# A change to a kernel

A Trainium2 kernel in raw Bass. Each change is traced through the code before it is run; then its result is given, and at the end why.

## The inputs

From the reference program:

~~~python
kernel_name = 'mk_conv_attn_hybrid_d4_conv_nhwc96_r4_de6c17'
~~~

The reference program's inputs, by name, type and shape:

~~~text
x: float32 [32, 56, 56, 24]
L0_conv_ln1_g: float32 [24]
L0_conv_ln1_b: float32 [24]
L0_conv_wq: float32 [24, 24]
L0_conv_wk: float32 [24, 24]
L0_conv_wv: float32 [24, 24]
L0_conv_wo: float32 [24, 24]
L0_conv_bo: float32 [24]
L0_conv_w1: float32 [24, 96]
L0_conv_b1: float32 [96]
L0_conv_w2: float32 [96, 24]
L0_conv_b2: float32 [24]
L0_conv_ln2_g: float32 [24]
L0_conv_ln2_b: float32 [24]
L1_conv_ln_w: float32 [24]
L1_conv_ln_b: float32 [24]
L1_conv_w_in: float32 [24, 96]
L1_conv_b_in: float32 [96]
L1_conv_conv_w: float32 [3, 3, 48, 24]
L1_conv_conv_b: float32 [24]
L2_attn_w1: float32 [48, 24]
L2_attn_bn1_gamma: float32 [48]
L2_attn_bn1_beta: float32 [48]
L2_attn_bn1_mean: float32 [48]
L2_attn_bn1_var: float32 [48]
L2_attn_r: float32 [48, 48]
L2_attn_i: float32 [48, 48]
L2_attn_rb: float32 [48]
L2_attn_ib: float32 [48]
L2_attn_w2: float32 [24, 48]
L2_attn_bn2_gamma: float32 [24]
L2_attn_bn2_beta: float32 [24]
L2_attn_bn2_mean: float32 [24]
L2_attn_bn2_var: float32 [24]
L2_ffn_W1: float32 [96, 24]
L2_ffn_b1: float32 [96]
L2_ffn_W2: float32 [24, 96]
L2_ffn_b2: float32 [24]
L3_attn_w1: float32 [48, 24]
L3_attn_bn1_gamma: float32 [48]
L3_attn_bn1_beta: float32 [48]
L3_attn_bn1_mean: float32 [48]
L3_attn_bn1_var: float32 [48]
L3_attn_r: float32 [48, 48]
L3_attn_i: float32 [48, 48]
L3_attn_rb: float32 [48]
L3_attn_ib: float32 [48]
L3_attn_w2: float32 [24, 48]
L3_attn_bn2_gamma: float32 [24]
L3_attn_bn2_beta: float32 [24]
L3_attn_bn2_mean: float32 [24]
L3_attn_bn2_var: float32 [24]
L3_ffn_W1: float32 [96, 24]
L3_ffn_b1: float32 [96]
L3_ffn_W2: float32 [24, 96]
L3_ffn_b2: float32 [24]
~~~

## The kernel

This version passes the check below. Parts that the changes do not touch are left out, as marked.

~~~python
import numpy as np
from contextlib import ExitStack
import concourse.bass as bass
from concourse import mybir
from concourse.alu_op_type import AluOpType as ALU
F32 = mybir.dt.float32
F16 = mybir.dt.float16
F8 = mybir.dt.float8e5
ACT = mybir.ActivationFunctionType
AX = mybir.AxisListType
B, HW, C = 32, 56, 24
NTOK = HW * HW
QI = 4
NQ = B // QI
RW = 32
WS, SHIFT, NH, DH = 7, 3, 3, 8
L = WS * WS
NW = HW // WS
TW = NW * L
HID = 96
HC = HID // RW
CI = 48
TR = 8
TT = TR * HW
# ... lines 25 to 30 stand in the diff
VW = DH + 1
PADL = 64
STEPS = NW * NW // 2
SIDE = PADL + L
HEADS_OF = [(0, 1), (2, 0), (1, 2)]
PADW = HW + 2
KEEP = [("center", 128), ("variance", 128), ("hmask", 3), ("wo", 128),
        ("bo", 1), ("b2", 1), ("cb", 1), ("f3", 2 * HW)]
NBN = 2 * (QI * CI + 2 * RW + 1)
RAW = [("d1", 128), ("d2", 128), ("wq", 128), ("wk", 128), ("wv", 3 * QI * 2 * VW), ("w1", HC * 128),
# ... lines 41 to 45 left out
       ("f1", 2 * HW), ("R0", PAIR), ("R1", PAIR), ("E0", 8 * PAIR), ("E1", 8 * PAIR)]
def offsets(table):
    at, out = 0, {}
# ... lines 49 to 65 left out
    at = GROUP_AT[g] + CR[g] * c
# ... lines 67 to 114 left out
def user_before(bank, k):
    same = [j for j in range(0 if k >= 0 else -NW, k) if bank(j) == bank(k)]
    return same[-1] if same else None
MLP_ORDER = [0, NW - 1] + list(range(1, NW - 1))
def rows_needed(i):
    rows = {(h - SHIFT) % HW // WS for h in range(TR * i, TR * i + TR)}
    return max(MLP_ORDER.index(w) for w in rows) + 1
def score_bank(k):
    return 2 if k < AHEAD and k % 2 else 0
def query_bank(u):
    return 6 if u else 5
def key_bank(u):
# ... lines 127 to 148 stand in the diff
    return n - scalar_fills(n)
FILLS = 2 * LAYER_STEPS
SC_FILLS, VE_FILLS = scalar_fills(FILLS), vector_fills(FILLS)
CHUNK = 6
def build_kernel(nc, x, keep, raw, g2, g4, out, nq=NQ):
    ctx = ExitStack()
    with ctx:
        def sb(name, shape, dt=F32):
            return ctx.enter_context(nc.sbuf_tensor(name, shape, dt))
# ... lines 158 to 170 stand in the diff
        sq = sb("sq", [128, 2, TT])
        lv = sb("lv", [128, 2, TT])
        rs = sb("rs", [128, 2, TT])
        wq = sb("wq", [128, 128])
        wk = sb("wk", [128, 128])
        wv = sb("wv", [128, 2, 2 * C])
        ident = sb("ident", [128, 128])
        spread = sb("spread", [128, 128])
        w1 = sb("w1", [128, HID])
        w2 = sb("w2", [HID, RW])
        wconv = sb("wconv", [128, 9, RW])
        mix1 = sb("mix1", [128, 2, QI * CI])
        mix2 = sb("mix2", [YR, 2, 2 * RW])
        ffn1 = sb("ffn1", [128, 2, HC, 128], F8)
        ffn2 = sb("ffn2", [128, 2, HC, 128], F8)
# ... lines 186 to 194 stand in the diff
        def K(name):
            at, n = KEEP_AT[name]
            return keep_sb[:, at:at + n]
        def R(name):
            at, n = RAW_AT[name]
            return area_h[:, at:at + n]
        xhc = xh[:, :].rearrange("p (w h) -> p w h", h=64)
        def part(area, at, *shape):
            n = int(np.prod(shape))
            v = area[:, at:at + n]
# ... lines 205 to 209 left out
        at = 0
        km, at = part(area_h, at, 2, NW, NH * L)
        qk, at = part(area_h, NTOK, 5, NW, PADL)
# ... lines 213 to 219 stand in the diff
        osb, at = part(area_y, 0, 2, TW)
        osn, at = part(area_y, at, 2, TW)
        lns, at = part(area_y, at, TW)
        rec, at = part(area_y, at, TW)
        assert at <= NTOK
        ring = area_z.rearrange("p (b u n) -> p b u n", b=2, n=NH * PADL)
        def value_blocks(b, jj):
            base = ring[64 * jj:64 * jj + L, b, :, 32 * jj:32 * jj + 1]
            return bass.AP(base.tensor, base.offset,
                           [*base.ap[0:1], [NH * PADL, 2 * NW], [PADL + DH, NH], [1, DH]])
        hid, _ = part(area_y, 0, 4, 2, TW)
        pad = area_t[:, 0:PADW * PADW].rearrange("p (h w) -> p h w", w=PADW)
        yc, at = [None, None], 0
        for g in range(GROUPS):
            yc[g], at = part(area_y, at, QI, CW[g])
# ... lines 235 to 246 stand in the diff
        at += HC * TT
        r16 = area_t[:, at:at + HC * TT // 2].bitcast(F16).rearrange("p (m n) -> p m n", m=HC)
        at += HC * TT // 2
        hq8 = area_t[:, at:at + HC * TT // 2].bitcast(F8).rearrange("p (b m n) -> p b m n", b=2, m=HC)
        at += HC * TT // 2
        o16 = area_t[:, at:at + TT].bitcast(F16).rearrange("p (b n) -> p b n", b=2)
        at += TT
        p16 = area_t[:, at:at + TT // 2].bitcast(F16)
        assert at + TT // 2 <= HW * PAIR
        loaded, tables_loaded = sem("weights_loaded"), sem("transform_tables_loaded")
        x_loaded, w2_loaded = sem("x_loaded"), sem("down_weights_loaded")
        stored = sem("quad_stored")
        su_pe, su_ve, su_sc = sem("setup_product"), sem("setup_vector"), sem("setup_root")
        centered, squared, var_made, logged, root, normed = (
            sem("centered"), sem("squared"), sem("variance_made"), sem("variance_logged"),
            sem("inverse_deviation"), sem("tile_normed"))
        q_made, k_made, v_made = sem("q_made"), sem("k_made"), sem("v_made")
        q_kept, k_kept, v_kept = sem("q_kept"), sem("k_kept"), sem("v_kept")
        q_masked, k_masked = sem("q_masked_by_head"), sem("k_masked_by_head")
        scored, maxed = sem("scores_made"), sem("row_max")
        max_turned, max_kept, max_rows = sem("max_turned"), sem("turned_max_kept"), sem("max_rows_written")
        cross, exped, weighed = sem("turned_scores_made"), sem("probs_ready"), sem("values_weighed")
# ... lines 269 to 275 stand in the diff
            sem("border_zeroed"), sem("conv_made"), sem("conv_negative_exp"), sem("conv_log"),
            sem("conv_sigmoid"), sem("silu_done"), sem("silu_at_its_image"), sem("conv_added"))
        terms_loaded, table_made, table_stored = (
# ... lines 279 to 284 stand in the diff
        f_up, f_half, f_relu, f_hid, f_down, f_out, f_bias, ffn_added = (
            sem("ffn_up"), sem("ffn_up_half"), sem("ffn_relu"), sem("ffn_hidden"), sem("ffn_down"),
            sem("ffn_down_half"), sem("ffn_biased"), sem("ffn_added"))
        passed_pe, passed_ve, passed_gp = sem("pe_passed"), sem("vector_passed"), sem("gpsimd_passed")
# ... lines 289 to 291 left out
        def _(sp):
            sp.dma_start(keep_sb[:, :], keep).then_inc(loaded, 16)
            sp.dma_start(area_h[:, 0:RAW_LOADED], raw[:, 0:RAW_LOADED]).then_inc(loaded, 16)
            sp.sem_inc(stored, 1)
            def load(q):
                sp.dma_start(xw[:, :], x[bass.ds(q, 1), :, :].rearrange("a p n -> (a p) n")
                             ).then_inc(x_loaded, 16)
            def store(q):
                for a, b in ((0, NT - 1), (NT - 1, NT)):
                    sp.wait_ge(ffn_added, q * 2 * NT + NT + b)
                    for j in range(QI):
                        sp.dma_start(out[bass.ds(q, 1), C * j:C * j + C, TT * a:TT * b].rearrange("a p n -> (a p) n"),
                                     xs[RW * j:RW * j + C, TT * a:TT * b]).then_inc(stored, 16)
            load(0)
            at = RAW_AT["m28"][0]
            sp.dma_start(m29[1:128, :], raw[0:127, at:at + QI * CI]).then_inc(m29_loaded, 16)
            sp.dma_start(m29[0:1, :], raw[127:128, at:at + QI * CI]).then_inc(m29_loaded, 16)
            at = RAW_AT["mix2_0"][0]
            for to, n, frm in ((0, CI, 0), (CI, 64 - CI, PAIR), (64, CI, CI)):
                sp.dma_start(down[to:to + n, :, :],
                             raw[frm:frm + n, at:at + 4 * RW].rearrange("p (l n) -> p l n", l=2)
                             ).then_inc(down_loaded, 16)
            for to, n, frm in ((0, HW, 0), (HW + 1, 64 - HW - 1, HW + 1), (64, HW, 0)):
                for u in range(2):
                    a, b = HW * u + frm, HW * u + frm + n
                    at = RAW_AT["f1"][0]
                    sp.dma_start(turns[to:to + n, u, :], raw[a:b, at:at + 2 * HW]).then_inc(terms_loaded, 16)
                    for l in range(2):
                        at = RAW_AT[f"R{l}"][0]
                        sp.dma_start(terms[to:to + n, l, u, :], raw[a:b, at:at + CI]).then_inc(terms_loaded, 16)
            for to in (HW, 64 + HW):
                for u in range(2):
                    sp.dma_start(turns[to:to + 1, u, :], g2[HW + u:HW + u + 1, 0, :]).then_inc(terms_loaded, 16)
                    for l in range(2):
                        at = RAW_AT[f"E{l}"][0] + PAIR * u
                        sp.dma_start(terms[to:to + 1, l, u, :], raw[0:1, at:at + CI]).then_inc(terms_loaded, 16)
            at = RAW_AT["w2"][0]
            for m in range(HC):
                sp.dma_start(w2[RW * m:RW * m + RW, :], raw[0:RW, at + 128 * m:at + 128 * m + RW]
# ... lines 331 to 341 stand in the diff
            def write_max_rows(q):
                for t in range(NW):
                    sp.wait_ge(max_kept, q * NW + t + 1)
                    sp.wait_ge(q_masked, q * NW + t + 1)
                    for j in range(QI):
                        g, jj = j // 2, j % 2
                        sp.dma_start(
                            qm[RW * j + 28:RW * j + 29, t % 3, :, :].rearrange("p w (h n) -> p (w h) n", n=L),
                            mxt[NW * NH * g:NW * NH * g + NW * NH, t % 2, PADL * jj:PADL * jj + L]
                        ).then_inc(max_rows, 16)
            def tables(q, between):
                if q == 0:
                    sp.wait_ge(max_rows, NW * 64)
                    load_transforms()
                sp.wait_ge(attended, q * NW + NW)
                sp.wait_ge(table_stored, 2 * CI // CHUNK * 16)
# ... lines 358 to 364 stand in the diff
                tables(q, lambda: load(q + 1))
                store(q)
            write_max_rows(nq - 1)
            tables(nq - 1, lambda: sp.sem_inc(x_loaded, 16))
            store(nq - 1)
            sp.wait_ge(stored, 1 + 32 * QI * nq)
# ... lines 371 to 378 stand in the diff
                    r = slice(64 * jj, 64 * jj + L)
                    for h, c in ((0, 24), (1, 25), (2, 26), (0, 27)):
                        o = PADL * h + RW * jj + c
# ... lines 382 to 387 stand in the diff
            gp.affine_select(ident[:, :], area_y[:, 0:128], [[-1, 128]], ALU.is_equal, 0.0,
                             base=0, channel_multiplier=1)
            gp.affine_select(spread[:, :].rearrange("p (j h d) -> p j h d", j=QI, h=RW // DH),
                             area_y[:, 0:128].rearrange("p (j h d) -> p j h d", j=QI, h=RW // DH),
                             [[-RW, QI], [-1, RW // DH], [0, DH]], ALU.is_equal, 0.0,
# ... lines 393 to 401 stand in the diff
                if n >= 1:
                    gp.wait_ge(table_stored, 16 * n)
                for u in range(2):
                    gp.tensor_tensor(
                        piece[:, u, :, :], terms[:, l, u, c0:c0 + CHUNK].unsqueeze(2).broadcast_to(whole),
                        turns[:, u, :].unsqueeze(1).broadcast_to(whole), ALU.mult).then_inc(table_made, 1)
                gp.wait_ge(table_made, 3 * n + 2)
                gp.tensor_tensor(piece[:, 0, :, :], piece[:, 0, :, :], piece[:, 1, :, :], ALU.add
                                 ).then_inc(table_made, 1)
                gp.wait_ge(table_made, 3 * n + 3)
                gp.dma_start(f1_all[l, :, 2 * HW * c0:2 * HW * (c0 + CHUNK)].rearrange("p (s n) -> p s n", n=2 * HW),
                             piece[:, 0, :, :]).then_inc(table_stored, 16)
            def input_pads():
# ... lines 415 to 426 stand in the diff
                gp.memset(pad[:, 0:1, :], 0.0)
                gp.memset(pad[:, HW + 1:HW + 2, :], 0.0)
                gp.memset(pad[:, 1:HW + 1, 0:1], 0.0)
# ... lines 430 to 433 left out
                for n_row, i in enumerate(MLP_ORDER):
                    gp.wait_ge(mlp_added, q * NW + n_row + 1)
                    gp.sem_inc(passed_gp, 1)
                    top = WS - SHIFT
                    rows = ((0, WS, WS * i + SHIFT),) if i < NW - 1 else (
# ... lines 439 to 441 left out
                    for a0, a1, h in rows:
                        for w0, we, b0, b1, c in cols:
                            n = (we - w0) * (b1 - b0)
                            ins = gp.tensor_copy(
                                ov[:, h:h + a1 - a0, c:c + n].rearrange("p h (w b) -> p h w b", b=b1 - b0),
# ... lines 447 to 463 stand in the diff
                at = h1[0:121, 0:1, 4 * j:4 * j + 1]
# ... lines 465 to 483 stand in the diff
            act.activation(R("var"), R("var"), ACT.Sqrt).then_inc(su_sc, 1)
            def square(q, which, i):
                k = LN_AT[which, i]
# ... lines 487 to 593 left out
            def mixer(q, l):
                for st in range(ST_FFN):
                    for j in range(ST_STEPS[st]):
                        n = step_of(l, st, j)
                        if on_scalar(n):
                            act.wait_ge(filled, q * FILLS + n + 1)
                            dst, src = mixer_move(st, j, n)
                            act.activation(dst, src, ACT.Relu if st in (ST_H, ST_F2) else ACT.Copy
                                           ).then_inc(sc_kept, 1)
            def ffn(q, l):
                for s in range(FFN_SLOTS):
# ... lines 605 to 617 left out
                    if 0 <= s - 1 < NT:
                        k = l * NT + s - 1
                        for m in range(HC):
# ... lines 621 to 623 left out
                            act.activation(a16[:, (s - 1) % 2, m, :], ps[:, 4 + m, 0:TT], ACT.Copy
# ... lines 625 to 633 left out
            for q in range(nq):
                window_attention(q)
                mlp(q)
                conv(q)
                for l in range(2):
                    mixer(q, l)
# ... lines 640 to 646 stand in the diff
                ve.wait_ge(su_ve, n_su[0])
            ve.wait_ge(loaded, 32)
            su(ve.tensor_scalar(R("var"), R("var"), EPS, None, ALU.add))
            ve.wait_ge(su_sc, 1)
            su(ve.reciprocal(R("var"), R("var")))
            su(ve.tensor_tensor(R("gamma"), R("gamma"), R("var"), ALU.mult))
            su(ve.tensor_tensor(R("mean"), R("mean"), R("gamma"), ALU.mult))
            su(ve.tensor_tensor(R("beta"), R("beta"), R("mean"), ALU.subtract))
            ve.wait_ge(down_loaded, 48)
            for l in range(2):
                a, b = l * QI * CI, (l + 1) * QI * CI
                su(ve.tensor_tensor(R("mean")[:, a:b], R("m28"), R("beta")[:, a:b], ALU.mult))
                su(ve.tensor_tensor(R("var")[:, a:b], R(f"mix1_{l}"), R("gamma")[:, a:b], ALU.mult))
                su(ve.tensor_tensor(mix1[:, l, :], R("var")[:, a:b], R("mean")[:, a:b], ALU.add))
                a = 2 * QI * CI + l * 2 * RW
                su(ve.tensor_tensor(mix2[:, l, :], down[0:YR, l, :],
                                    R("gamma")[0:YR, a:a + 2 * RW], ALU.mult))
# ... lines 664 to 696 left out
            def scale(q, which, i, o, **kw):
# ... lines 698 to 703 left out
                if kw:
                    ve.sem_inc(passed_ve, 1)
                ve.tensor_tensor(o, a, b, ALU.mult, **kw).then_inc(normed, 1)
# ... lines 707 to 713 left out
            def window_attention(q):
                for n in range(-8, STEPS + 5):
                    t, dw = n // 4, n % 4
                    k = n + AHEAD
                    if 0 <= k < STEPS:
# ... lines 719 to 722 left out
                        ve.tensor_reduce(
                            mx[0:SIDE, u % 2, :].rearrange("p (g c r) -> p g c r", g=2, c=4)[:, :, k % 4],
                            ps[0:SIDE, score_bank(k):score_bank(k) + 2, 0:6 * L].rearrange(
                                "p g (r n) -> p g r n", n=L),
                            AX.X, ALU.max).then_inc(maxed, 1)
                    if dw == 0 and 0 <= t - 2 < NW:
                        sl = slice(TW * (t - 2), TW * (t - 1))
                        ve.wait_ge(projected, q * NW + t - 1)
                        ve.scalar_tensor_tensor(xw[:, sl], ps[:, 5, 0:TW], K("bo"), xw[:, sl],
                                                ALU.add, ALU.add).then_inc(attended, 1)
                    if dw == 0 and 0 <= t - 3 < NW:
                        scale_windows(q, LN_WIN2, t - 3)
                    if dw == 1 and t + 2 < NW:
# ... lines 736 to 739 left out
                        ve.tensor_tensor(
                            km[:, u % 2, :, :].rearrange("p w (h n) -> p w h n", n=L),
                            ks[:, u % 3, :, 0:L].unsqueeze(2).broadcast_to([128, NW, NH, L]),
                            K("hmask").unsqueeze(1).unsqueeze(3).broadcast_to([128, NW, NH, L]),
                            ALU.mult).then_inc(k_masked, 1)
                    if dw == 2 and 0 <= t + 1 < NW:
# ... lines 746 to 752 stand in the diff
                            ins = ve.tensor_copy(
                                value_blocks(u % 2, jj),
                                ps[64 * jj:64 * jj + L, 7, 0:NW * 2 * C].rearrange(
                                    "p (u h d) -> p u h d", h=NH, d=DH))
                        ins.then_inc(v_kept, 1)
                    if dw == 3 and t + 2 < NW:
# ... lines 759 to 762 left out
                        ve.tensor_tensor(
                            qm[:, u % 3, :, :].rearrange("p w (h n) -> p w h n", n=L),
                            qs[:, u % 2, :, 0:L].unsqueeze(2).broadcast_to([128, NW, NH, L]),
                            K("hmask").unsqueeze(1).unsqueeze(3).broadcast_to([128, NW, NH, L]),
                            ALU.mult).then_inc(q_masked, 1)
                    if dw == 2 and 0 <= t - 1 < NW:
# ... lines 769 to 771 left out
                        ve.tensor_tensor(osn[:, (t - 1) % 2, :], osb[:, (t - 1) % 2, :], rec, ALU.mult
                                         ).then_inc(out_normed, 1)
            def mlp(q):
                for i in range(NW):
# ... lines 776 to 778 left out
                    ve.scalar_tensor_tensor(xw[:, sl], ps[:, down_bank(i), 0:TW], K("b2"), xw[:, sl],
                                            ALU.add, ALU.add).then_inc(mlp_added, 1)
            def conv(q):
                for i in range(NT):
                    scale_conv(q, i)
                for g in range(GROUPS):
                    for p in range(2):
# ... lines 786 to 788 left out
                        ve.scalar_tensor_tensor(o, ps[:, 4 * g + 2 * p:4 * g + 2 * p + 2, 0:CW[g]], K("cb"), o,
                                                ALU.add, ALU.mult).then_inc(silued, 1)
                    for c in range(CHUNKS):
                        sl = chunk_rows(g, c)
                        ve.wait_ge(conv_moved, (q * GROUPS + g) * CHUNKS + c + 1)
                        ve.tensor_tensor(xs[:, sl], xs[:, sl], ps[:, 4 * g + c, 0:CW[g]], ALU.add
# ... lines 795 to 799 left out
            def mixer(q, l):
                for st in range(ST_FFN):
                    for j in range(ST_STEPS[st]):
# ... lines 803 to 810 stand in the diff
                            ins.then_inc(ve_kept, 1)
            def ffn(q, l):
                o = l * (HC + 1)
                for s in range(FFN_SLOTS):
                    if s < NT:
                        n = step_of(l, ST_FFN, s)
                        ve.wait_ge(filled, q * FILLS + n + 1)
                        sl = slice(TT * s, TT * s + TT)
                        ve.scalar_tensor_tensor(xs[:, sl], ps[:, 7, 0:TT], bn_bias[:, l:l + 1],
                                                xs[:, sl], ALU.add, ALU.add).then_inc(ve_kept, 1)
                    if 0 <= s - 1 < NT:
                        scale(q, LN_FFN(l), s - 1, xq8[:, TT * (s - 1):TT * s], saturate=False)
# ... lines 823 to 826 left out
                    if 0 <= s - 2 < NT:
# ... lines 828 to 831 left out
                        ve.tensor_scalar(p16, o16[:, s % 2, :], fb[:, o + HC:o + HC + 1], None,
                                         ALU.add).then_inc(f_bias, 1)
                        ve.wait_ge(f_bias, q * 2 * NT + k + 1)
                        sl = slice(TT * (s - 2), TT * (s - 1))
                        ve.tensor_tensor(xs[:, sl], xs[:, sl], p16, ALU.add).then_inc(ffn_added, 1)
                    if 0 <= s - 1 < NT:
                        b, k = (s - 1) % 2, l * NT + s - 1
                        for m in range(HC):
# ... lines 840 to 842 left out
                            ve.tensor_scalar(r16[:, m, :], a16[:, b, m, :], fb[:, o + m:o + m + 1],
                                             0.0, ALU.add, ALU.max).then_inc(f_relu, 1)
                        ve.wait_ge(f_relu, (q * 2 * NT + k + 1) * HC)
                        if k >= 2:
                            ve.wait_ge(f_down, q * 2 * NT + k - 1)
                        ve.sem_inc(passed_ve, 1)
# ... lines 849 to 854 stand in the diff
                mlp(q)
                conv(q)
                for l in range(2):
# ... lines 858 to 860 left out
        def _(pe):
            def mm(o, a, b, start=True, stop=True):
                return pe.matmul(o, a, b, start=start, stop=stop)
            pe.wait_ge(loaded, 32)
            mm(ps[:, 0, 0:128], R("d1"), R("wq")).then_inc(su_pe, 1)
            mm(ps[:, 0, 128:256], R("d1"), R("wk")).then_inc(su_pe, 1)
            mm(ps[:, 0, 256:256 + 3 * QI * 2 * VW], R("d1"), R("wv")).then_inc(su_pe, 1)
            mm(ps[:, 1, 0:HC * 128], R("d2"), R("w1")).then_inc(su_pe, 1)
            mm(ps[0:CI, 1, HC * 128:HC * 128 + RW], R("win")[0:RW, :], R("d3")[0:RW, :]).then_inc(su_pe, 1)
            def conv_weights():
                pe.wait_ge(su_ve, N_WIN)
                mm(ps[:, 0, 0:9 * RW], R("d1")[0:CI, :], R("conv")[0:CI, :]).then_inc(su_pe, 1)
            def keep_busy(bank, n):
# ... lines 874 to 892 left out
            def norm(q, which):
# ... lines 894 to 901 left out
                pe.wait_ge(pads_ready, 3)
            def first_keys(q):
                xt = xh[:, 0:TW]
                mm(ps[:, key_bank(0), 0:TW], wk[:, :], xt).then_inc(k_made, 1)
                mm(ps[:, query_bank(0), 0:TW], wq[:, :], xt).then_inc(q_made, 1)
            def window_attention(q):
                def quadrants(bank, still, moving, w, dst):
                    for j in range(QI):
                        g, jj = j // 2, j % 2
                        r = slice(RW * j, RW * j + RW)
                        ins = mm(ps[PADL * jj:PADL * jj + PADL, bank + g, dst:dst + NH * L],
# ... lines 913 to 919 stand in the diff
                    t, dw = n // 4, n % 4
                    k = n + AHEAD
                    if 0 <= k < STEPS:
# ... lines 923 to 930 left out
                        pe.sem_inc(passed_pe, 1)
                        for i in range(2):
                            ins = quadrants(score_bank(k), qs[:, u % 2], km[:, u % 2], 2 * (k % 4) + i, NH * L * i)
                        ins.then_inc(scored, 1)
                    if 0 <= n < STEPS:
# ... lines 936 to 941 left out
                        pe.sem_inc(passed_pe, 1)
# ... lines 943 to 962 left out
                    if dw == 0 and 1 <= t + 2 < NW:
# ... lines 964 to 969 left out
                        mm(ps[:, 7, 0:TW], wk[:, :], xt).then_inc(k_made, 1)
# ... lines 971 to 974 left out
                        mm(ps[:, 6, 0:TW], wq[:, :], xt).then_inc(q_made, 1)
                    if dw == 1 and 0 <= t - 1 < NW:
# ... lines 977 to 979 left out
                        mm(ps[:, 5, 0:TW], spread[:, :], osb[:, (t - 1) % 2, :]).then_inc(sum_spread, 1)
# ... lines 981 to 992 left out
                    if dw == 3 and 0 <= t - 1 < NW:
                        pe.wait_ge(out_normed, q * NW + t)
                        mm(ps[:, 5, 0:TW], K("wo"), osn[:, (t - 1) % 2, :]).then_inc(projected, 1)
# ... lines 996 to 1004 left out
            def mlp(q):
                pe.wait_ge(w2_loaded, 16 * HC)
                for i in range(NW + 1):
                    if i < NW:
# ... lines 1009 to 1014 left out
                        for p in range(2):
# ... lines 1016 to 1018 left out
                            pe.sem_inc(passed_pe, 1)
# ... lines 1020 to 1024 left out
                    if i >= 1:
# ... lines 1026 to 1029 left out
                        pe.sem_inc(passed_pe, 1)
# ... lines 1031 to 1034 left out
            def conv(q):
# ... lines 1036 to 1038 left out
                def tap(g, n):
                    dy, dx = n // 3, n % 3
                    pe.sem_inc(passed_pe, 1)
# ... lines 1042 to 1048 left out
                def move(g):
                    pe.wait_ge(silued, (q * GROUPS + g + 1) * 2)
                    pe.sem_inc(passed_pe, 1)
# ... lines 1052 to 1097 left out
                move(1)
                for i in range(1, NT):
                    variance_mix(i)
                    if i + 2 < NT:
# ... lines 1102 to 1112 stand in the diff
                    pe.wait_ge(ve_kept, q * VE_FILLS + vector_fills(n))
                f3 = K("f3").rearrange("p (r n) -> p r n", r=2)
                keep_busy(5, 2)
                pe.wait_ge(normed, ln_count(q, LN_AT[LN_MIX(l), NT - 1]))
                pe.wait_ge(extra, q * 2 + l + 1)
                for j in range(ST_STEPS[ST_H]):
                    n = step_of(l, ST_H, j)
                    bank_free(n)
                    pe.sem_inc(passed_pe, 1)
                    for i in range(4):
                        w = 4 * j + i
                        for g in range(2):
                            r = slice(64 * g, 64 * g + 64)
                            ins = mm(ps[r, bank_of(n), PAIR * i:PAIR * i + PAIR],
                                     xhc[r, w, :], mix1[r, l, PAIR * g:PAIR * g + PAIR])
# ... lines 1128 to 1187 stand in the diff
                    if s < NT:
                        if s >= 3:
                            pe.wait_ge(f_out, q * 2 * NT + l * NT + s - 2)
                        elif s >= 1:
                            pe.wait_ge(ve_kept, q * VE_FILLS + vector_fills(step_of(l, ST_FFN, s)))
# ... lines 1193 to 1200 stand in the diff
                        pe.wait_ge(f_half, (q + 1) * 2 * NT * HC)
                        first_keys(q + 1)
                    if 0 <= s - 1 < NT:
# ... lines 1204 to 1208 left out
                    if 0 <= s - 2 < NT:
                        i = s - 2
                        k = q * 2 * NT + l * NT + i
                        if s < NT:
                            pe.wait_ge(ve_kept, q * VE_FILLS + vector_fills(step_of(l, ST_FFN, s) + 1))
# ... lines 1214 to 1216 left out
                        pe.sem_inc(passed_pe, 1)
                        for m in range(HC):
                            ins = mm(ps[:, 7, 0:TT], ffn2[:, l, m, :], hq8[:, i % 2, m, :],
                                     start=m == 0, stop=m == HC - 1)
                        ins.then_inc(f_down, 1)
                    if 0 <= s - 1 < NT:
# ... lines 1223 to 1227 left out
                        for m in range(HC):
                            if i >= 1:
                                pe.wait_ge(f_half, (k - 1) * HC + m + 1)
                            pe.sem_inc(passed_pe, 1)
                            mm(ps[:, 4 + m, 0:TT], ffn1[:, l, m, :], xq8[:, TT * i:TT * i + TT]
                               ).then_inc(f_up, 1)
                    if s < NT:
                        pe.wait_ge(ve_kept, q * VE_FILLS + vector_fills(step_of(l, ST_FFN, s) + 1))
# ... lines 1236 to 1257 left out
    at, n = offsets(table)
# ... lines 1259 to 1278 left out
def _constants():
# ... lines 1280 to 1299 left out
    w, k1, k2 = np.ogrid[:HW, :HW, :HW]
    a = 2 * np.pi * (w * (k1 + HW * k2) % NTOK) / NTOK
    g2 = np.zeros((120, HW, 2, HW))
# ... lines 1303 to 1305 left out
    k1, n2, n1 = np.ogrid[:HW, :HW, :HW]
    a = 2 * np.pi * (k1 * (n2 + HW * n1) % NTOK) / NTOK
    g4 = np.zeros((120, HW, HW))
# ... lines 1309 to 1315 left out
def kernel(**inputs):
# ... lines 1317 to 1319 left out
    c, g2, g4 = _constants()
# ... lines 1321 to 1397 left out
~~~

## The check

Each version is built for the chip and then run in the instruction-level simulator with its race detector on. The run must end, and the outputs must be finite and agree with the reference within bounds. A version can fail by a data race, a semaphore race, a deadlock, NaN or inf, wrong values, a read of memory that it has not written, or a refusal by the build. The simulator fills memory that was never written with NaN and refuses most reads of bytes that still belong to an earlier tile.

## Change 1, to the kernel above

~~~diff
--- before.py
+++ after.py
@@ -25,6 +25,7 @@
 NT = HW // TR
 EPS = 1e-5
 BIG = 1e30
+LARGE = 3.4028234e38
 AHEAD = 6
 PAIR = 2 * CI
 YR = 64 + CI
@@ -127,22 +128,34 @@
     return 7 if u else 4
 def down_bank(i):
     return 6 + (i + 1) % 2
-ST_H, ST_F1, ST_F2 = 0, 1, 2
-ST_STEPS = [HW // 4, 2 * CI // 4, 2 * HW // 4, PAIR // 8, HW // 8, PAIR // 8, HW // 8, NT]
-ST_FFN = 7
+ST_H, ST_F1, ST_F2, ST_I1, ST_I2, ST_FFN = range(6)
+FOLDS = 14
+HALF = HW // 2 + 1
+ST_STEPS = [HW // 4, CI // 4, FOLDS + 2, 2 * CI // 8, HW // 4, NT]
 MIX_STEPS = sum(ST_STEPS[:ST_FFN])
 LAYER_STEPS = sum(ST_STEPS)
-def ST_I1(a):
-    return 3 + 2 * a
-def ST_I2(a):
-    return 4 + 2 * a
 def step_of(l, stage, j=0):
     return l * LAYER_STEPS + sum(ST_STEPS[:stage]) + j
+def stage_of(n):
+    n %= LAYER_STEPS
+    for stage, steps in enumerate(ST_STEPS):
+        if n < steps:
+            return stage, n
+        n -= steps
 def bank_of(n):
-    return n % LAYER_STEPS % 8
+    stage, j = stage_of(n)
+    if stage in (ST_F1, ST_F2):
+        return 2 * (j % 4)
+    return j % 8
+def step_before(n):
+    stage, j = stage_of(n)
+    deep = 4 if stage in (ST_F1, ST_F2) else 8
+    return n - deep if j >= deep else None
 def on_scalar(n):
-    n %= LAYER_STEPS
-    return n < MIX_STEPS and n % 2 == 0
+    stage, j = stage_of(n)
+    if stage == ST_F2:
+        return j >= FOLDS
+    return stage != ST_FFN and j % 2 == 0
 def scalar_fills(n):
     return sum(on_scalar(i) for i in range(n))
 def vector_fills(n):
@@ -158,13 +171,14 @@
         def sem(name):
             return ctx.enter_context(nc.semaphore(name))
         keep_sb = sb("keep_sb", [128, KEEP_N])
-        g2_sb = sb("g2_sb", [121, HW, 3 * HW])
+        g2_sb = sb("g2_sb", [120, HALF, 3 * HW])
         turns = sb("turns", [121, 2, 2 * HW])
         terms = sb("terms", [121, 2, 2, CI])
         piece = sb("piece", [121, 2, CHUNK, 2 * HW])
         f1_all = nc.dram_tensor("f1_all", (2, 121, CI * 2 * HW), F32, kind="Internal").ap()
         spike = sb("spike", [128, 1])
-        g4_sb = sb("g4_sb", [120, HW, HW])
+        g4_sb = sb("g4_sb", [122, HW, 2, HW])
+        clip = sb("clip", [112, 2])
         xw = sb("xw", [128, NTOK])
         xs = sb("xs", [128, NTOK])
         act_bias = sb("act_bias", [128, 2])
@@ -186,9 +200,9 @@
         fb8 = sb("fb8", [128, 2 * (HC + 1)], F8)
         fb = sb("fb", [128, 2 * (HC + 1)])
         bn_bias = sb("bn_bias", [128, 2])
-        area_hz = sb("area_hz", [128, 2 * 64 * PAIR])
+        area_hz = sb("area_hz", [128, 2 * NTOK + 64 * PAIR])
         area_ty = sb("area_ty", [128, HW * PAIR + NTOK + HW * 64])
-        area_h, area_z = area_hz[:, 0:64 * PAIR], area_hz[:, 64 * PAIR:]
+        area_h, area_z = area_hz[:, 0:2 * NTOK], area_hz[:, 2 * NTOK:]
         area_t, area_y = area_ty[:, 0:HW * PAIR], area_ty[:, HW * PAIR:HW * PAIR + NTOK]
         xh = area_ty[:, HW * PAIR + NTOK:]
         ps = ctx.enter_context(nc.psum_tensor("ps", [128, 8, 512], F32))
@@ -213,7 +227,7 @@
         qs, ks = qk[:, 0:2], qk[:, 2:5]
         mx, at = part(area_h, at, 2, 2 * NW * NH)
         mxt, at = part(area_h, at, 2, SIDE)
-        assert at <= 64 * PAIR
+        assert at <= 2 * NTOK
         qm, at = part(area_t, 0, 3, NW, NH * L)
         pt, at = part(area_t, at, 2, 2, 6 * L)
         assert at <= HW * PAIR
@@ -235,12 +249,16 @@
         assert at <= NTOK
         h1 = area_h[:, 0:CI * 120].rearrange("p (s w) -> p s w", w=120)
         f1s = area_z[:, 0:CI * 2 * HW].rearrange("p (s n) -> p s n", n=2 * HW)
-        zz = [area.rearrange("p (s k) -> p s k", k=64) for area in (area_h, area_z)]
+        zz = [area_h[:, CI * 2 * HALF * a:CI * 2 * HALF * (a + 1)].rearrange("p (s k) -> p s k", k=HALF)
+              for a in range(2)]
+        def zcols(a, c, m):
+            at = 2 * HALF * (CI * a + c)
+            return area_h[0:112, at:at + m]
         vv = area_t[:, :].rearrange("p (n s) -> p n s", s=PAIR)
         tt = area_ty[:, 0:2 * HW * PAIR].rearrange("p (r k s) -> p r k s", r=2, s=PAIR)
         m29, at = part(area_t, 0, QI * CI)
         down, at = part(area_t, at, 2, 2 * RW)
-        yy = [area_y[:, :], area_h[:, 0:NTOK]]
+        yy = area_h[:, 0:2 * NTOK].rearrange("p (g n) -> p g n", g=2)
         xq8 = area_t[:, 0:NTOK // 4].bitcast(F8)
         at = NTOK // 4
         a16 = area_t[:, at:at + HC * TT].bitcast(F16).rearrange("p (b m n) -> p b m n", b=2, m=HC)
@@ -269,7 +287,8 @@
         out_kept, sum_spread, sum_logged, sum_inverted = (
             sem("pair_out_kept"), sem("sums_spread"), sem("sum_logged"), sem("sum_inverted"))
         out_normed, projected, attended = sem("out_normed"), sem("projected"), sem("attention_added")
-        ring_ready, pads_ready = sem("value_ring_zeroed"), sem("mixer_pads_zeroed")
+        ring_ready, pads_ready = sem("value_ring_zeroed"), sem("ring_area_zeroed")
+        gaps_zeroed, signs_made = sem("last_table_zeroed"), sem("turn_signs_made")
         up_made, geglu, down_made, mlp_added, reordered = (
             sem("mlp_up"), sem("gelu_done"), sem("mlp_down"), sem("mlp_added"), sem("tile_reordered"))
         border, conved, neg_exped, log1ped, sigmoided, silued, conv_moved, conv_added = (
@@ -279,6 +298,7 @@
             sem("terms_loaded"), sem("table_product"), sem("table_stored"))
         table_loaded, m29_loaded, down_loaded = (
             sem("table_loaded"), sem("spike_rows_loaded"), sem("mixer_down_weights_loaded"))
+        half_folded = sem("back_half_clipped")
         extra, filled, sc_kept, ve_kept = (
             sem("input_pads_set"), sem("mixer_filled"), sem("mixer_kept_by_scalar"),
             sem("mixer_kept_by_vector"))
@@ -331,11 +351,13 @@
                              ).then_inc(w2_loaded, 16)
             def load_transforms():
                 for r in (0, 64):
-                    sp.dma_start(g2_sb[r:r + HW + 1, :, HW:3 * HW], g2[0:HW + 1, :, :]).then_inc(tables_loaded, 16)
-                    sp.dma_start(g2_sb[r:r + HW, :, 0:HW], g2[64:64 + HW, :, 0:HW]).then_inc(tables_loaded, 16)
-                    sp.dma_start(g2_sb[r + HW:r + HW + 1, :, 0:HW], g2[HW + 2:HW + 3, :, 0:HW]
-                                 ).then_inc(tables_loaded, 16)
-                sp.dma_start(g4_sb[:, :, :], g4).then_inc(tables_loaded, 16)
+                    sp.dma_start(g2_sb[r:r + HW, :, HW:3 * HW], g2[0:HW, 0:HALF, :]).then_inc(tables_loaded, 16)
+                    sp.dma_start(g2_sb[r:r + HW, :, 0:HW], g2[64:64 + HW, 0:HALF, 0:HW]).then_inc(tables_loaded, 16)
+                sp.wait_ge(gaps_zeroed, 1)
+                for r in (0, 64):
+                    for g in range(2):
+                        sp.dma_start(g4_sb[r + HALF * g:r + HALF * (g + 1), :, g, :], g4[r:r + HALF, :, :]
+                                     ).then_inc(tables_loaded, 16)
             def load_table(q, l):
                 sp.dma_start(f1s[0:121, :, :], f1_all[l].rearrange("p (s n) -> p s n", n=2 * HW)
                              ).then_inc(table_loaded, 16)
@@ -358,7 +380,7 @@
                 load_table(q, 0)
                 sp.wait_ge(reordered, q * NW + NW)
                 between()
-                sp.wait_ge(filled, q * FILLS + step_of(0, ST_I2(1)))
+                sp.wait_ge(filled, q * FILLS + step_of(0, ST_F2))
                 load_table(q, 1)
             for q in range(nq - 1):
                 write_max_rows(q)
@@ -371,8 +393,9 @@
         @block.gpsimd
         def _(gp):
             def zero_ring():
-                gp.memset(qk[:, :, :, L:PADL], 0.0)
                 gp.memset(area_z, 0.0).then_inc(pads_ready, 1)
+            def zero_key_pads():
+                gp.memset(qk[:, :, :, L:PADL], 0.0).then_inc(ring_ready, 1)
             def ones_in_ring():
                 gp.sem_inc(passed_gp, 1)
                 for jj in range(2):
@@ -382,6 +405,7 @@
                         ins = gp.memset(ring[r, :, :, o:o + 1], 1.0)
                 ins.then_inc(ring_ready, 1)
             gp.wait_ge(su_ve, N_SETUP_VE)
+            zero_key_pads()
             zero_ring()
             gp.memset(area_y[:, 0:128], 1.0).then_inc(pads_ready, 1)
             gp.wait_ge(pads_ready, 2)
@@ -393,9 +417,20 @@
                              base=-C, channel_multiplier=1).then_inc(pads_ready, 1)
             gp.wait_ge(pads_ready, 3)
             ones_in_ring()
+            gp.wait_ge(ring_ready, 2)
+            gp.memset(g4_sb[:, :, :, :], 0.0).then_inc(gaps_zeroed, 1)
+            gp.wait_ge(gaps_zeroed, 1)
+            gp.memset(clip[:, :], 0.0).then_inc(signs_made, 1)
+            gp.wait_ge(signs_made, 1)
+            gp.affine_select(clip[:, 0:1], clip[:, 0:1], [[0, 1]], ALU.is_ge, -LARGE,
+                             base=HW - 1, channel_multiplier=-1)
+            gp.affine_select(clip[:, 1:2], clip[:, 1:2], [[0, 1]], ALU.is_ge, LARGE,
+                             base=-HW, channel_multiplier=1).then_inc(signs_made, 1)
             gp.wait_ge(loaded, 32)
-            gp.wait_ge(ring_ready, 1)
             gp.wait_ge(terms_loaded, 30 * 16)
+            back = turns[:, :, HW + HALF:2 * HW]
+            gp.tensor_scalar(back, back, -1.0, None, ALU.mult).then_inc(signs_made, 1)
+            gp.wait_ge(signs_made, 3)
             whole = [121, CHUNK, 2 * HW]
             for n in range(2 * CI // CHUNK):
                 l, c0 = n // (CI // CHUNK), CHUNK * (n % (CI // CHUNK))
@@ -415,12 +450,6 @@
                 gp.memset(xhc[:, 1:HW, HW:64], 0.0)
                 gp.memset(xhc[:, 0, HW + 1:64], 0.0)
                 gp.tensor_copy(xhc[:, 0, HW:HW + 1], spike[:, :]).then_inc(extra, 1)
-            def middle_pads(q, l):
-                gp.wait_ge(filled, q * FILLS + step_of(l, ST_F2))
-                gp.sem_inc(passed_gp, 1)
-                for z in zz:
-                    ins = gp.memset(z[:, :, HW:64], 0.0)
-                ins.then_inc(pads_ready, 1)
             for q in range(nq):
                 gp.wait_ge(attended, q * NW + NW)
                 gp.sem_inc(passed_gp, 1)
@@ -447,17 +476,19 @@
                                 xv[:, i, a0:a1, w0:we, b0:b1])
                     ins.then_inc(reordered, 1)
                 input_pads()
-                middle_pads(q, 0)
-                gp.wait_ge(filled, q * FILLS + step_of(0, ST_I1(0)))
+                gp.wait_ge(filled, q * FILLS + step_of(0, ST_I1))
                 gp.sem_inc(passed_gp, 1)
                 input_pads()
-                middle_pads(q, 1)
-                gp.wait_ge(filled, q * FILLS + step_of(1, ST_I2(1)))
+                gp.wait_ge(filled, q * FILLS + step_of(1, ST_I2))
                 gp.sem_inc(passed_gp, 1)
                 zero_ring()
-                gp.wait_ge(pads_ready, 3 + 3 * q + 3)
+                gp.wait_ge(pads_ready, 3 + q + 1)
                 ones_in_ring()
-                gp.wait_ge(ring_ready, q + 2)
+                gp.wait_ge(ring_ready, 2 * q + 3)
+                gp.wait_ge(filled, q * FILLS + FILLS)
+                gp.sem_inc(passed_gp, 1)
+                zero_key_pads()
+                gp.wait_ge(ring_ready, 2 * q + 4)
         def mixer_move(stage, j, n):
             bank = bank_of(n)
             if stage == ST_H:
@@ -465,19 +496,22 @@
                 dst = bass.AP(at.tensor, at.offset, [*at.ap[0:1], [64, 2], [120, CI], [1, 4]])
                 return dst, ps[0:121, bank, 0:4 * PAIR].rearrange("p (w a s) -> p a s w", a=2, s=CI)
             if stage == ST_F1:
-                s0 = CI * (j % 2) + 4 * (j // 2)
-                return (tt[0:120, :, :, s0:s0 + 4].rearrange("p r k s -> p (r k) s"),
-                        ps[0:120, bank, 0:TT].rearrange("p (s n) -> p n s", n=2 * HW))
+                return (tt[0:120, :, :, 8 * j:8 * j + 8].rearrange("p r k (s g) -> p (r k) s g", g=2),
+                        ps[0:120, bank:bank + 2, 0:TT].rearrange("p g (s n) -> p n s g", n=2 * HW))
             if stage == ST_F2:
-                k0 = 4 * (j // 2)
-                return (zz[j % 2][0:112, :, k0:k0 + 4],
-                        ps[0:112, bank, 0:4 * PAIR].rearrange("p (k s) -> p s k", s=PAIR))
-            a = (stage - 3) // 2
-            if stage == ST_I1(a):
-                return (vv[0:120, :, 8 * j:8 * j + 8],
-                        ps[0:120, bank, 0:TT].rearrange("p (s n) -> p n s", n=HW))
-            return (yy[a][0:YR, :].rearrange("p (h w) -> p h w", w=HW)[:, :, 8 * j:8 * j + 8],
-                    ps[0:YR, bank, 0:TT].rearrange("p (w h) -> p h w", h=HW))
+                return (zz[j % 2][0:112, :, 0:HALF:HALF - 1].rearrange("p s k -> p k s"),
+                        ps[0:112, bank, 0:2 * PAIR].rearrange("p (k s) -> p k s", k=2))
+            if stage == ST_I1:
+                c = 8 * (j // 2)
+                return (vv[0:122, :, CI * (j % 2) + c:CI * (j % 2) + c + 8],
+                        ps[0:122, bank, 0:TT].rearrange("p (s n) -> p n s", n=HW))
+            return (yy[0:YR, :, :].rearrange("p g (h w) -> p (g h) w", w=HW)[:, :, 4 * j:4 * j + 4],
+                    ps[0:YR, bank, 0:TT].rearrange("p (w h) -> p h w", h=2 * HW))
+        def folded(j, n):
+            w = min(4, HALF - 2 - 4 * (j // 2))
+            dst = zz[j % 2][0:112, :, 1 + 4 * (j // 2):1 + 4 * (j // 2) + w]
+            src = ps[0:112, bank_of(n):bank_of(n) + 2, :].rearrange("p b (i s) -> p s (b i)", i=2)
+            return dst, src[:, PAIR:2 * PAIR, 0:w], src[:, 0:PAIR, 0:w]
         @block.scalar
         def _(act):
             act.wait_ge(su_ve, 1)
@@ -640,7 +674,7 @@
                     ffn(q, l)
         @block.vector
         def _(ve):
-            n_su = [0]
+            n_su, n_half = [0], [0]
             def su(ins):
                 n_su[0] += 1
                 ins.then_inc(su_ve, 1)
@@ -746,7 +780,7 @@
                         u = t + 1
                         ve.wait_ge(v_made, q * NW + u + 1)
                         if u == 0:
-                            ve.wait_ge(ring_ready, q + 1)
+                            ve.wait_ge(ring_ready, 2 * q + 2)
                         if u >= 2:
                             ve.wait_ge(weighed, q * STEPS + 4 * u - 4)
                         for jj in range(2):
@@ -803,8 +837,17 @@
                         n = step_of(l, st, j)
                         if not on_scalar(n):
                             ve.wait_ge(filled, q * FILLS + n + 1)
+                            if st == ST_F2:
+                                dst, back, front = folded(j, n)
+                                ve.tensor_scalar(dst, back, clip[:, 0:1], clip[:, 1:2], ALU.max, ALU.min
+                                                 ).then_inc(half_folded, 1)
+                                n_half[0] += 1
+                                ve.wait_ge(half_folded, n_half[0])
+                                ve.scalar_tensor_tensor(dst, front, 0.0, dst, ALU.max, ALU.add
+                                                        ).then_inc(ve_kept, 1)
+                                continue
                             dst, src = mixer_move(st, j, n)
-                            if st in (ST_H, ST_F2):
+                            if st == ST_H:
                                 ins = ve.tensor_scalar(dst, src, 0.0, None, ALU.max)
                             else:
                                 ins = ve.tensor_copy(dst, src)
@@ -849,6 +892,7 @@
                         ve.tensor_copy(hq8[:, b, :, :], r16, saturate=False).then_inc(f_hid, 1)
             for i in range(NW):
                 scale_windows(0, LN_FIRST, i)
+            ve.wait_ge(signs_made, 2)
             for q in range(nq):
                 window_attention(q)
                 scale_windows(q, LN_WIN2, NW - 1)
@@ -913,7 +957,7 @@
                                  still[r, w, :], moving[r, w, :])
                     return ins
                 pe.wait_ge(normed, q * LN_N + NW)
-                pe.wait_ge(ring_ready, q + 1)
+                pe.wait_ge(ring_ready, 2 * q + 2)
                 if q >= 1:
                     pe.wait_ge(f_out, q * 2 * NT)
                 for n in range(-8, STEPS + 4):
@@ -1102,11 +1146,12 @@
                         center_mix(i + 2)
             def mixer(q, l):
                 def bank_free(n):
-                    if n % LAYER_STEPS >= 8:
-                        if on_scalar(n - 8):
-                            pe.wait_ge(sc_kept, q * SC_FILLS + scalar_fills(n - 7))
+                    k = step_before(n)
+                    if k is not None:
+                        if on_scalar(k):
+                            pe.wait_ge(sc_kept, q * SC_FILLS + scalar_fills(k + 1))
                         else:
-                            pe.wait_ge(ve_kept, q * VE_FILLS + vector_fills(n - 7))
+                            pe.wait_ge(ve_kept, q * VE_FILLS + vector_fills(k + 1))
                 def all_kept(n):
                     if scalar_fills(n):
                         pe.wait_ge(sc_kept, q * SC_FILLS + scalar_fills(n))
@@ -1128,60 +1173,66 @@
                     ins.then_inc(filled, 1)
                 all_kept(step_of(l, ST_F1))
                 pe.wait_ge(table_loaded, q * 32 + l * 16 + 16)
-                for j in range(0, ST_STEPS[ST_F1], 2):
+                for j in range(ST_STEPS[ST_F1]):
                     n = step_of(l, ST_F1, j)
                     bank_free(n)
-                    bank_free(n + 1)
                     pe.sem_inc(passed_pe, 1)
                     for i in range(4):
-                        c, o = 2 * j + i, 2 * HW * i
+                        c, o = 4 * j + i, 2 * HW * i
                         for g in range(2):
                             r = slice(64 * g, 64 * g + HW + 1)
-                            ins = mm(ps[0:120, bank_of(n + g), o:o + 2 * HW], h1[r, c, :], f1s[r, c, :])
-                            if i == 3:
-                                ins.then_inc(filled, 1)
+                            ins = mm(ps[0:120, bank_of(n) + g, o:o + 2 * HW], h1[r, c, :], f1s[r, c, :])
+                    ins.then_inc(filled, 1)
                 all_kept(step_of(l, ST_F2))
-                pe.wait_ge(tables_loaded, 16 * 7)
-                for j in range(0, ST_STEPS[ST_F2], 2):
+                pe.wait_ge(tables_loaded, 16 * 8)
+                def spectrum(k1, bank, o, moving):
+                    for r in range(2):
+                        for a in range(2):
+                            rows = slice(64 * a, 64 * a + HW)
+                            b = tt[rows, r, k1:HW - k1 + 1:HW - 2 * k1, :] if moving == 2 else tt[rows, r, k1, :]
+                            ins = mm(ps[0:112, bank + 2 * a, o:o + moving * PAIR],
+                                     g2_sb[rows, k1, HW - HW * r:3 * HW - HW * r], b, start=r == 0, stop=r == 1)
+                            if r == 1:
+                                yield ins
+                for j in range(0, FOLDS, 2):
                     n = step_of(l, ST_F2, j)
                     bank_free(n)
                     bank_free(n + 1)
                     pe.sem_inc(passed_pe, 1)
+                    last = min(4, HALF - 2 - 2 * j) - 1
+                    for i in range(last + 1):
+                        for ins in spectrum(2 * j + 1 + i, bank_of(n) + i // 2, 256 * (i % 2), 2):
+                            if i == last:
+                                ins.then_inc(filled, 1)
+                n = step_of(l, ST_F2, FOLDS)
+                bank_free(n)
+                bank_free(n + 1)
+                pe.sem_inc(passed_pe, 1)
+                for ins in spectrum(0, bank_of(n), 0, 1):
+                    pass
+                for ins in spectrum(HALF - 1, bank_of(n), PAIR, 1):
+                    ins.then_inc(filled, 1)
+                all_kept(step_of(l, ST_I1))
+                for j in range(ST_STEPS[ST_I1]):
+                    n = step_of(l, ST_I1, j)
+                    bank_free(n)
+                    pe.sem_inc(passed_pe, 1)
+                    for i in range(8):
+                        c, o = 8 * (j // 2) + i, HW * i
+                        mm(ps[0:64, bank_of(n), o:o + HW], zcols(j % 2, c, 64), f3[0:112, 0, :])
+                        ins = mm(ps[64:122, bank_of(n), o:o + HW], zcols(j % 2, c, 2 * HALF), f3[0:112, 1, :])
+                    ins.then_inc(filled, 1)
+                all_kept(step_of(l, ST_I2))
+                for j in range(ST_STEPS[ST_I2]):
+                    n = step_of(l, ST_I2, j)
+                    bank_free(n)
+                    pe.sem_inc(passed_pe, 1)
                     for i in range(4):
-                        k1 = 2 * j + i
-                        for r in range(2):
-                            for a in range(2):
-                                rows = slice(64 * a, 64 * a + HW)
-                                ins = mm(ps[0:112, bank_of(n + a), PAIR * i:PAIR * i + PAIR],
-                                         g2_sb[rows, k1, HW - HW * r:3 * HW - HW * r],
-                                         tt[rows, r, k1, :], start=r == 0, stop=r == 1)
-                                if i == 3 and r == 1:
-                                    ins.then_inc(filled, 1)
-                for a in range(2):
-                    if a == 0:
-                        all_kept(step_of(l, ST_I1(0)))
-                        pe.wait_ge(pads_ready, 3 + 3 * q + l + 1)
-                    for j in range(ST_STEPS[ST_I1(a)]):
-                        n = step_of(l, ST_I1(a), j)
-                        bank_free(n)
-                        for i in range(8):
-                            s, o = 8 * j + i, HW * i
-                            mm(ps[0:64, bank_of(n), o:o + HW], zz[a][0:112, s, :], f3[0:112, 0, :])
-                            ins = mm(ps[64:120, bank_of(n), o:o + HW], zz[a][0:112, s, 0:HW],
-                                     f3[0:112, 1, :])
-                        ins.then_inc(filled, 1)
-                    all_kept(step_of(l, ST_I2(a)))
-                    for j in range(ST_STEPS[ST_I2(a)]):
-                        n = step_of(l, ST_I2(a), j)
-                        bank_free(n)
-                        pe.sem_inc(passed_pe, 1)
-                        for i in range(8):
-                            n2 = 8 * j + i
-                            mm(ps[0:64, bank_of(n), HW * i:HW * i + HW],
-                               vv[0:120, n2, 0:64], g4_sb[:, n2, :])
-                            ins = mm(ps[64:YR, bank_of(n), HW * i:HW * i + HW],
-                                     vv[0:120, n2, CI:PAIR], g4_sb[:, n2, :])
-                        ins.then_inc(filled, 1)
+                        n2, o = 4 * j + i, 2 * HW * i
+                        b = g4_sb[:, n2, :, :].rearrange("p g h -> p (g h)")
+                        mm(ps[0:64, bank_of(n), o:o + 2 * HW], vv[0:122, n2, 0:64], b)
+                        ins = mm(ps[64:YR, bank_of(n), o:o + 2 * HW], vv[0:122, n2, CI:PAIR], b)
+                    ins.then_inc(filled, 1)
                 all_kept(step_of(l, ST_FFN))
             def ffn(q, l):
                 for s in range(FFN_SLOTS):
@@ -1193,8 +1244,8 @@
                         for g in range(2):
                             for a in range(2):
                                 o = 64 * g + RW * a
-                                ins = mm(ps[o:o + RW, 7, 0:TT], mix2[:, l, RW * g:RW * g + RW],
-                                         yy[a][0:YR, TT * s:TT * s + TT])
+                                ins = mm(ps[o:o + RW, 7, 0:TT], mix2[:, l, RW * a:RW * a + RW],
+                                         yy[0:YR, g, TT * s:TT * s + TT])
                         ins.then_inc(filled, 1)
                     if l == 1 and s == NT + 1 and q + 1 < nq:
                         pe.wait_ge(normed, ln_count(q, LN_AT[LN_WIN1, 0]))
~~~

### Trace

1. The hunks, in order.
- Constants: `LARGE`; `HALF` = 29, `FOLDS` = 14, `ST_STEPS` = [14, 12, 16, 12, 14, 7]; new `bank_of`, `step_before`, `on_scalar`.
- Buffers: `g2_sb` [120, 29, 168], `g4_sb` [122, 56, 2, 56], `clip`; `area_h` grows to 6272; `zz`, `zcols`, `yy` all lie in `area_h`.
- Semaphores: `gaps_zeroed`, `signs_made`, `half_folded`.
- Sync: eight table DMAs; `load_table(q, 1)` waits for step `ST_F2`.
- GpSimd: `zero_key_pads` split off; `g4_sb` zeroed; `clip` built; part of `turns` negated; `middle_pads` removed; counts renumbered.
- `mixer_move` views rewritten and `folded` added.
- Vector: two-instruction fold; waits on `ring_ready` and `signs_made`.
- PE: F1, F2, I1, I2 rewritten; the `mix2` and `yy` indices swapped.

2. Space. `g2_sb` goes from 37632 to 19488 B, `g4_sb` from 12544 to 25088 B, `area_hz` grows 512 B, `clip` takes 8 B. The net change is about 5 KB less per partition.

3. Counts. `ring_ready`: key pads give 1, ones give 2; each q adds ones (2q+3) and key pads (2q+4). PE and Vector wait for 2q+2, which is 2, 4, up to 16. `pads_ready`: 3 in setup, then one `zero_ring` per q, matching `3 + q + 1`. The removed `middle_pads` takes its PE wait with it. `tables_loaded`: 4 + 4 DMAs give 128 = `16 * 8`.

4. Can increment 3 of `signs_made` meet Vector's wait for 2? The Trainium skill ("TensorE: Matmul & The Clock Gate") gives GPSIMD as strict FIFO per Q7 core. An instruction completes when all cores are done, so the negation cannot complete ahead of the selects. Both selects follow `gp.wait_ge(signs_made, 1)` and write separate columns. The negation follows the `terms_loaded` wait, and `wait_ge(signs_made, 3)` precedes the table products.

5. F1. j = 0..11, banks 2(j%4)+g, channels 4j+i up to 47, 448 columns per bank. Row tile g = 0 always writes even banks and g = 1 odd banks. One `filled` per step. j = 4 waits for the move of j = 0, which read banks 0 and 1. The move puts s = 2c+g, matching `(s g)` against `p n s g`; three free dimensions on both sides.

6. F2. j = 0: k1 = 1..4, banks 0–1 for a = 0, 2–3 for a = 1. j = 2: k1 = 5..8, banks 4–7. j = 12: `last` = min(4, 3) − 1 = 2, k1 = 25..27, banks 0–3. The slice gives k = 1, 55 for k1 = 1 and 27, 29 for k1 = 27. Each group of 192 columns at offset 0 or 256 finishes (`stop=r == 1`) before the next `start` in that bank, so no open sum loses its written bits. The generator yields twice at `i == last`, a = 0 first, giving `filled` n+1 and n+2.

7. `folded`. `(b i)` has stride 256; front is s = 0..95, back is 96..191. For j = 12, w = 27 − 24 = 3, so the unwritten fourth slot is not read. The destination columns are 1..27. Each instruction has one PSUM tensor input. The read of `dst` follows `ve.wait_ge(half_folded, n_half[0])`, and the Python counter runs on across q as the semaphore does. `ve_kept` sits on the second instruction, which is what `bank_free` needs.

8. Steps 14 and 15. Banks 4 and 6; `step_before` gives 10 and 11, the last readers of banks 4–7. Columns 0:96 hold k1 = 0 and 96:192 hold k1 = 28; Scalar writes `zz` columns 0 and 28. Vector meanwhile reads banks 0–3 and writes other columns. All 29 columns of all 96 rows get written.

9. I1. Does `zcols(…, 64)` read unwritten bytes? The largest start is 58·95 = 5510, ending at 5574, six past the end of `zz` at 5568. Offsets 5568..5573 are `h1` channel 46, w = 48..53, written on partitions 0:121 by stage H. The values are finite. They reach `vv` partitions 58..63, where `g4_sb` stays zero: the DMAs fill rows 0..57 and 64..121 only, after `sp.wait_ge(gaps_zeroed, 1)`. `vv` overwrites `tt` only after `all_kept(step_of(l, ST_I1))`.

10. I2. 14 steps, n2 up to 55, 4·112 = 448 columns, contraction over 122 partitions on both operands. `yy` overwrites `zz` after `all_kept(step_of(l, ST_I2))`. Partitions 0:48 hold a = 0, 64:112 hold a = 1, and g is the free index. The FFN therefore picks `mix2` block `RW * a` and `yy[…, g, …]`, and the output offset 64g+32a is unchanged.

11. Does `yy`, now covering 3136..6272, collide with `qk`, `mx`, `mxt`? The pad memset waits `filled` ≥ q·FILLS + FILLS, the last FFN read of `yy`. PE reads the pads after `ring_ready` 2q+2. `first_keys(q + 1)` is issued at s = NT+1, after those reads, and matmuls complete in order, so `k_made` and `q_made` order the later writes. The lines that copy into `qs` and `ks` are left out; their source has TW = 8·49 columns, while the memset touches only L:PADL. PE reaches FILLS before it waits on `ring_ready`, so no cycle forms.

12. `area_z` now holds only `f1s` and the ring. `load_table(q, 1)` waits until F1 of layer 0 has read the table; `zero_ring` waits past F1 of layer 1. `input_pads` writes `xh`, which overlaps `tt` from 8512, after F2's last read.

13. Values. With k = k1 + 56·k2, the conjugate of Z[−k] is the k1 table applied to the conjugate of T[56−k1]. Negating columns HW+29..2HW−1 of `turns`, for both u and the spike row, conjugates exactly k = 29..55. `clip` gives (0, LARGE) on partitions below 56, a ReLU, and (−LARGE, 0) above, min(x, 0), which is −ReLU of the unconjugated imaginary part. The sum is Y[k] + conj Y[−k], which keeps the real part of the inverse. k1 = 0 and 28 stay unfolded and unnegated. `LARGE` lies below the fp32 maximum of 3.40282347e38. The bodies of the g2, g4 and f3 tables are left out.

14. Operand legality. The F2 moving operand [56, 2, 96] has steps up to 54·96 = 5184 elements, inside the 16-bit step field named in the Trainium skill ("SBUF — State Buffer"). Its 192 output columns stay in one bank. Both pointer scalars are fp32 with 112 partitions. GpSimd touches no PSUM.

15. Weighing. No printed line shows a fault. The riskiest new access is the pad memset inside `yy`, closed by `gp.wait_ge(filled, q * FILLS + FILLS)`; next is the over-long `zcols` read, closed by stage H's writes and the zero rows of `g4_sb`. What remains open is the table layout in omitted lines and the builder's handling of stepped slices. The version is expected to pass.

Verdict before the run: it passes the check (chance of passing: 80 in 100).

### Result

The version passed the check. It also gave the right result on a Trainium2 chip.

## Why change 1 passed

A near version failed with a data race:

~~~text
RaceCondition: Serialization hazard (Pool instruction with Q7 core 0 writing SBUF partitions 64-79 then Pool instruction with Q7 core 4 writing SBUF partitions 64-79): the earlier instruction is Pool instruction #133 and engine Pool is only synchronized with Pool instructions through #125 when the current instruction issues; two Q7 cores both reading, or both writing, the same 16 SBUF partitions at the same time can corrupt data and hang the Pool engine (seen on trn2 hardware). Make the Pool engine wait for the earlier instruction's completion before it issues the current one.
Earlier instruction:
[cut]
~~~

From that version to this one:

~~~diff
--- before.py
+++ after.py
@@ -485,4 +485,5 @@
                 gp.wait_ge(pads_ready, 3 + q + 1)
                 ones_in_ring()
+                gp.wait_ge(ring_ready, 2 * q + 3)
                 gp.wait_ge(filled, q * FILLS + FILLS)
                 gp.sem_inc(passed_gp, 1)
~~~

The weakest place is GpSimd's per-quad tail, where `zero_key_pads()` now follows `ones_in_ring()`. The ones are memsets on `slice(64 * jj, 64 * jj + L)`, partitions 64..112 for jj = 1. The pad memset on `qk[:, :, :, L:PADL]` spans all 128. `gp.wait_ge(ring_ready, 2 * q + 3)` makes Pool wait for the last ones memset, which carries the increment.

The near version lacks that line, and `gp.wait_ge(filled, q * FILLS + FILLS)` tracks only PE. The message names core 0 and core 4 both writing partitions 64-79, with Pool synchronized through #125 and the earlier instruction #133. That gap of 8 matches the 2 × 4 memsets of `ones_in_ring`, so the pair is likely the last ones memset and the pad memset.

The rule comes from the message: two Q7 cores must not write the same 16 partitions at once, although the bytes here differ. The Trainium skill ("GPSIMD Engine Reference") says consecutive Pool instructions are no barrier between cores.

The original kernel had `gp.wait_ge(ring_ready, q + 2)` at this place; setup has `gp.wait_ge(ring_ready, 2)`. The near version on a chip: not run.

The trace in hindsight. Steps 5 to 11 carried the forecast by closing the bank, fold and `area_h` overlap risks. The risk the near version exposed stayed untested: step 3 counted `ring_ready` at 2q+3 without asking what GpSimd's own wait orders, and step 15 named the pad memset as riskiest but closed it only with the `filled` wait, which covers the `yy` reads and not the preceding ones memsets. Step 11 rested on the left-out copies into `qs` and `ks`, step 13 on the left-out table bodies. The pass and the right chip result settle the table layout and the stepped slices.

To carry over. When a change puts a GpSimd write after another GpSimd write that starts at a different partition and shares partitions with it, check that a wait or an explicit drain on GpSimd makes sure of the earlier instruction's completion, even if the bytes are disjoint and a wait on another engine stands between them.
